# A change to a kernel

A Trainium2 kernel in raw Bass. Each change is traced through the code before it is run; then its result is given, and at the end why.

## The inputs

From the reference program:

~~~python
kernel_name = 'mk_gps_d2_gnn_r16_a80ff8'
~~~

The reference program's inputs, by name, type and shape:

~~~text
x: float32 [6250, 256]
src: int32 [100000]
dst: int32 [100000]
edge_weight: float32 [100000]
L0_gnn_w1: float32 [256, 256]
L0_gnn_gamma1: float32 [256]
L0_gnn_beta1: float32 [256]
L0_gnn_w2: float32 [256, 256]
L0_gnn_eps_weight: float32 [1]
L0_gnn_gamma_h: float32 [256]
L0_gnn_beta_h: float32 [256]
L0_mix_wq: float32 [256, 256]
L0_mix_bq: float32 [256]
L0_mix_wk: float32 [256, 256]
L0_mix_bk: float32 [256]
L0_mix_wv: float32 [256, 256]
L0_mix_bv: float32 [256]
L0_mix_wo: float32 [256, 256]
L0_mix_bo: float32 [256]
L0_ffn_router_w: float32 [32, 256]
L0_ffn_router_b: float32 [32]
L0_ffn_W1: float32 [32, 256, 64]
L0_ffn_b1: float32 [32, 64]
L0_ffn_W2: float32 [32, 64, 256]
L0_ffn_b2: float32 [32, 256]
L1_gnn_W1: float32 [256, 256]
L1_gnn_b1: float32 [256]
L1_gnn_W2: float32 [256, 256]
L1_gnn_b2: float32 [256]
L1_mix_W_qk: float32 [2, 256, 256]
L1_mix_b_qk: float32 [2, 256]
L1_mix_W_v: float32 [256, 256]
L1_mix_b_v: float32 [256]
L1_mix_gamma: float32 [256]
L1_mix_beta: float32 [256]
L1_ffn_W_fx: float32 [256, 512]
L1_ffn_b_fx: float32 [512]
L1_ffn_W_x: float32 [256, 512]
L1_ffn_b_x: float32 [512]
L1_ffn_W_slice: float32 [64, 64]
L1_ffn_b_slice: float32 [64]
L1_ffn_W_q: float32 [64, 64]
L1_ffn_W_k: float32 [64, 64]
L1_ffn_W_v: float32 [64, 64]
L1_ffn_W_out: float32 [512, 256]
L1_ffn_b_out: float32 [256]
L1_ffn_temperature: float32 [1, 8, 1, 1]
~~~

## The kernel

This version passes the check below. Parts that the changes do not touch are left out, as marked.

~~~python
from contextlib import ExitStack
import concourse.bass as bass
from concourse import mybir
F32 = mybir.dt.float32
I32 = mybir.dt.int32
BF16 = mybir.dt.bfloat16
ALU = mybir.AluOpType
ACT = mybir.ActivationFunctionType
AX = mybir.AxisListType
N, E, D = 6250, 100000, 256
P = 128
C = D // P
BODY = 2 * P
FULL = N // BODY
LAST = N - FULL * BODY
NTILE = 2 * FULL + 1
# ... lines 17 to 33 left out
def wait(eng, sem, value, gate=None):
    if isinstance(value, int):
        if value > 0:
            eng.wait_ge(sem, value)
        return
    eng.wait_ge(sem, value)
    if gate is not None:
        eng.sem_inc(gate, 1)
# ... lines 42 to 45 left out
def rows(ap, i, tiles, width=None):
    if len(tiles) == 2:
        return ap[bass.ds(i * BODY, BODY), :].rearrange("(j p) d -> p j d", p=P)
    return ap[FULL * BODY:N, :].rearrange("(j p) d -> p j d", j=1)
def bcast_rows(ap, n):
    return bass.AP(tensor=ap.tensor, offset=ap.offset, ap=[[0, P], [1, n]])
class Kit:
    pass
class Stage:
# ... lines 55 to 64 left out
                def _(pool):
                    for s in self.sems:
                        pool.sem_clear(s)
        self.ctx.close()
    def sem(self, name):
        if name in POOL_DMA:
            return self.pool_dma(name)
        s = self.ctx.enter_context(self.nc.semaphore(name + self.tag))
        self.sems.append(s)
        return s
    def pool_dma(self, name):
        return self.kit.ctx.enter_context(self.nc.semaphore(name + self.tag))
    def sb(self, name, shape, dt=F32):
        return self.ctx.enter_context(self.nc.sbuf_tensor(name + self.tag, shape, dt))
def pe_turn(kit, eng, bank, src, tiles, done):
    for j, w in enumerate(tiles):
        for c in range(C):
            ins = eng.transpose(bank[:, c * BODY + j * P:c * BODY + j * P + w],
                                src[0:w, j, c * P:(c + 1) * P], kit.ident[0:w, 0:w])
    ins.then_inc(done, 1)
def halves(ap):
    return ap.rearrange("p (c n) -> p c n", c=C)
# ... lines 87 to 90 left out
        self.first, self.last = n == 0, n == FULL
        self.tiles = (LAST,) if self.last else (P, P)
        self.w, self.k, self.wt = self.tiles[0], len(self.tiles), sum(self.tiles)
def pipeline(eng, *steps):
    for p in range(FULL + 1 + max(lag for _, lag in steps)):
        for step, lag in steps:
            if 0 <= p - lag <= FULL:
                step(Unit(p - lag))
def free(eng, sem, u, step=1, gate=None):
    wait(eng, sem, (u.n - (SLOTS - 1)) * step, gate)
class Slots:
    def __init__(self, st, name, shape, dt=F32, dma=None):
# ... lines 103 to 109 left out
    def load(self, eng, u, src):
        eng.dma_start(self.part(u), rows(src, u.n, u.tiles)).then_inc(self.sem[u.j], 16)
# ... lines 112 to 120 left out
class PipedNorm:
    def __init__(self, st, tag, src, width=D, dma="pool", xn=None):
# ... lines 123 to 127 left out
        self.xn = xn if xn is not None else Slots(st, f"pxn{tag}", [P, 2, width], dma=dma)
# ... lines 129 to 131 left out
    def moments(self, dve, u):
# ... lines 133 to 144 left out
        free(pool, self.xn_done, u, gate=gate)
        pool.tensor_tensor(self.rs[u][0:u.w, 0:u.k], self.ve[u][0:u.w, 0:u.k], self.k.mhalf[0:u.w, 0:u.k], ALU.pow).then_inc(self.rs_done, 1)
    def normalise(self, dve, u):
# ... lines 148 to 154 left out
def stage_setup(nc, kit, a, d):
    k = kit
    with Stage(nc, kit) as st:
# ... lines 158 to 168 left out
        step = st.sem("step")
# ... lines 170 to 174 left out
            def _(sp):
                full, rest = E // GE, E % GE
                even = full - full % 16
                sp.wait_ge(mset, 1)
                for to, name in ((epad_i[:, 0, :], "src"), (epad_i[:, 1, :], "dst"), (eew[:], "edge_weight")):
                    for g, n, w in ((0, even, GE), (even, full - even, GE), (full, 1, rest)):
                        sp.dma_start(to[g:g + n, 0:w].rearrange("g (c e) -> g c e", c=(16 if n == 1 else 1)),
                                     a[name][g * GE:g * GE + n * w].rearrange("(g c e) -> g c e", g=n, c=(16 if n == 1 else 1))).then_inc(eld, 16)
                sp.wait_ge(eld, EDGE_LOADS)
                sp.dma_start(d.dst.rearrange("(g e) -> g e", e=GE), epad_i[0:NG, 1, :]).then_inc(eld, 16)
                sp.wait_ge(eld, EDGE_LOADS + 16)
            @block.scalar
            def _(act):
                def load(dst, src):
                    act.dma_start(dst, src, allow_slow_non_contiguous=True).then_inc(wld, 16)
                    nload[0] += 1
# ... lines 191 to 321 left out
def stage_front(nc, kit, a, d):
    k = kit
    with Stage(nc, kit) as st:
        x = Slots(st, "x", [P, 2, D], dma="sp")
        xnT = Slots(st, "xnT", [P, C, BODY])
# ... lines 327 to 330 left out
        one_done, turned, xnT_done, key_psum, z_done, e_done, kf_done, sum_done, gsp, gpool = (
            st.sem(n) for n in "one_done turned xnT_done key_psum z_done e_done kf_done sum_done gsp gpool".split())
        with nc.Block() as block:
            @block.sync
            def _(sp):
                def load(u):
                    free(sp, nm.xn_done, u, gate=gsp)
                    x.load(sp, u, a["x"])
                pipeline(sp, (load, 0))
            @block.gpsimd
            def _(pool):
                def store(u):
                    wait(pool, nm.xn_done, u.n + 1, gpool)
                    nm.xn.store(pool, u, d.xn, D)
                pipeline(pool, (lambda u: nm.root(pool, u, gpool), 0), (store, 1))
                nm.xn.all_sent(pool)
            @block.vector
            def _(dve):
                for b in nm.xn.buf:
                    dve.memset(b[:, :, D:D + 1], 1.0).then_inc(one_done, 1)
                def moments(u):
                    x.landed(dve, u)
                    nm.moments(dve, u)
                def normalise(u):
# ... lines 355 to 357 left out
                def add_bias(u):
# ... lines 359 to 369 left out
            def _(act):
                def copy_xnT(u):
# ... lines 372 to 375 left out
                def exp(u):
# ... lines 377 to 382 left out
            def _(pe):
                pe.wait_ge(one_done, SLOTS)
                def turn(u):
# ... lines 386 to 395 left out
                def keys(u):
# ... lines 397 to 456 left out
class Side:
    XN = 3
    longest, follows = 1, False
    def __init__(self, st, a, d):
        self.st, self.k, self.a, self.d = st, st.kit, a, d
        self.xnT = st.sb("side_xnT", [P, C, P])
        self.loaded = [st.sem(f"side_loaded{j}") for j in range(self.XN)]
        self.turned, self.xnT_done = st.sem("side_turned"), st.sem("side_xnT_done")
        self.sp, self.act, self.dve, self.pe = (self.move, 0), {2: [(self.copy_xnT, 0)]}, {}, {0: [(self.turn, 0)]}
        self.make()
    def engine(self, sp=None, act=None, dve=None, pe=None):
        self.e_sp, self.e_act, self.e_dve, self.e_pe = sp, act, dve, pe
# ... lines 469 to 472 left out
    def turn(self, i, w):
# ... lines 474 to 478 left out
        ins.then_inc(self.turned, 1)
    def copy_xnT(self, i, w):
        act = self.e_act
        wait(act, self.turned, i + 1)
        wait(act, self.xnT_read, i)
        act.activation(self.xnT[:, :, 0:w], chunks(self.k.bank[2])[:, :, 0:w], ACT.Copy).then_inc(self.xnT_done, 1)
    def sp_end(self, sp):
        pass
class LinearAttention(Side):
    def make(self):
        st = self.st
        self.loads = 2
        self.xn = [st.sb(f"side_xn{j}", [P, D]) for j in range(self.XN)]
# ... lines 492 to 497 left out
        (self.q_psum, self.e_done, self.q_done, self.nrm_psum, self.nr_done, self.qn_done, self.mix_psum,
         self.s_done, self.back, self.half, self.xm_done, self.sent) = (
            st.sem("side_" + n) for n in "q_psum e_done q_done nrm_psum nr_done qn_done mix_psum s_done back half xm_done sent".split())
# ... lines 501 to 504 left out
    def move(self, i, w):
        sp, d = self.e_sp, self.d
        wait(sp, self.xm_done, i - self.XN + 1)
        sp.dma_start(self.xn[self.slot(i)][0:w, :], tile_rows(d.xn, i, w)).then_inc(self.loaded[self.slot(i)], 16)
        sp.dma_start(self.x[self.slot(i)][0:w, :], tile_rows(self.a["x"], i, w)).then_inc(self.loaded[self.slot(i)], 16)
# ... lines 510 to 512 left out
        sp, d, w = self.e_sp, self.d, width(i)
# ... lines 514 to 519 left out
    def query(self, i, w):
        pe, k = self.e_pe, self.k
        wait(pe, self.xnT_done, i + 1)
# ... lines 523 to 527 left out
    def exp(self, i, w):
# ... lines 529 to 548 left out
    def normalise(self, i, w):
# ... lines 550 to 555 left out
        dve.tensor_tensor(q[:, :, 0:w], q[:, :, 0:w], self.nr[:, :, 0:w], ALU.mult).then_inc(self.qn_done, 1)
# ... lines 557 to 564 left out
    def add_bias(self, i, w):
        act, k = self.e_act, self.k
# ... lines 567 to 571 left out
    def turn_back(self, i, w):
        pe, k = self.e_pe, self.k
        wait(pe, self.s_done, i + 1)
        wait(pe, self.half, i)
        for c in range(C):
            ins = pe.transpose(k.bank[6][0:w, c * P:(c + 1) * P], self.s[:, c, 0:w], k.ident[:])
        ins.then_inc(self.back, 1)
    def sum(self, i, w):
        dve, k, j = self.e_dve, self.k, self.slot(i)
        wait(dve, self.back, i + 1)
        self.has_loaded(dve, i)
        wait(dve, self.sent, 16 * i)
        dve.tensor_tensor(self.xm[0:w, :], k.bank[6][0:w, 0:D], self.x[j][0:w, :], ALU.add).then_inc(self.half, 1)
        wait(dve, self.half, i + 1)
        dve.tensor_tensor(self.xm[0:w, :], self.xm[0:w, :], self.xn[j][0:w, :], ALU.add).then_inc(self.xm_done, 1)
# ... lines 587 to 592 stand in the diff
        self.d = d
        self.xn = [st.sb(f"side_xn{j}", [P, 2, D + 1]) for j in range(self.XN)]
        self.loaded = [st.sem(f"side_loaded{j}") for j in range(self.XN)]
        self.xnT = st.sb("side_xnT", [P, C, BODY])
        self.z = st.sb("side_z", [P, 2, D])
        self.h = [chunks(k.wq0[:, c, :]) for c in range(C)]
        self.t = [st.sb(f"side_t{j}", [P, D]) for j in range(self.T)]
        self.stored = [st.sem(f"side_stored{j}") for j in range(self.T)]
        self.A, self.AT, self.qb, self.lam = k.m0, k.wg1, k.ks, st.sb("lam", [P, C, D])
        self.mean_var, self.lam_stat = st.sb("lam_mv", [P, C, 2]), st.sb("lam_stat", [P, C, 6])
        self.rsum, self.dev, self.scl, self.shf = (st.sb("lam_" + n, [P, C]) for n in "rsum dev scl shf".split())
# ... lines 604 to 617 stand in the diff
    def engine(self, sp=None, act=None, dve=None, pe=None):
        self.e_sp, self.e_act, self.e_dve, self.e_pe = sp, act, dve, pe
        if dve is not None:
            for t in self.xn:
# ... lines 622 to 633 stand in the diff
        sp, w = self.e_sp, width(i)
        sp.wait_ge(self.t_done, i + 1)
        sp.dma_start(tile_rows(self.d.t2, i, w), self.t[i % self.T][0:w, :]).then_inc(self.stored[i % self.T], 16)
    def sp_end(self, sp):
        for i in range(NTILE - self.SENT, NTILE):
# ... lines 639 to 663 stand in the diff
                ins = pe.matmul(k.bank[3][0:w, j * D:(j + 1) * D], self.xnT[:, c, j * P:j * P + w], k.wkv1[:, c, 0:D], start=(c == 0), stop=(c == C - 1))
        ins.then_inc(self.k_psum, 1)
    def add_bias(self, u, _):
        if u >= self.KEYS:
            return
        dve, k, tiles = self.e_dve, self.k, self.tiles(u)
# ... lines 670 to 675 stand in the diff
        if u >= self.KEYS:
            return
        act, tiles = self.e_act, self.tiles(u)
        z = self.z[0:tiles[0], 0:len(tiles), :]
        wait(act, self.z_done, u + 1)
        act.activation(z, z, ACT.Exp).then_inc(self.e_done, 1)
    def sum(self, u, _):
        if u >= self.KEYS:
            return
# ... lines 685 to 690 stand in the diff
            for c in range(C):
                ins = pe.matmul(k.bank[4 + c][:, 0:D + 1], self.z[0:w, j, c * P:(c + 1) * P], self.xn[u % self.XN][0:w, j, :], start=(u == 0 and j == 0), stop=last)
        ins.then_inc(self.summed, 1)
    def scale(self, i, w):
        dve, k = self.e_dve, self.k
        at = slice(i * P, i * P + w)
        wait(dve, self.t_psum, i - 1)
        dve.tensor_tensor(self.h[i % 2][:, :, 0:w], k.accT[:, :, at], over_halves(k.dinv[:, at], w), ALU.mult).then_inc(self.scaled, 1)
    def relu(self, i, w):
        act, k, h = self.e_act, self.k, self.h[i % 2]
# ... lines 701 to 704 left out
    def product(self, i, w):
        pe, k = self.e_pe, self.k
        wait(pe, self.h_done, i + 1)
        wait(pe, self.own_done, i)
        for c in range(C):
            ins = pe.matmul(k.bank[6][0:w, 0:D], self.h[i % 2][:, c, 0:w], k.wg2[:, c, :], start=(c == 0), stop=(c == C - 1))
        ins.then_inc(self.t_psum, 1)
    def scale_t(self, i, w):
        act, k = self.e_act, self.k
        wait(act, self.t_psum, i + 1)
        wait(act, self.stored[i % self.T], 16 * (i // self.T))
        wait(act, self.t_turned, i - self.T + 1)
        act.activation(self.t[i % self.T][0:w, :], k.bank[6][0:w, 0:D], ACT.Copy, scale=k.wdeg[0:w, i:i + 1]).then_inc(self.t_done, 1)
    def turn_t(self, i, w):
        pe, k = self.e_pe, self.k
        wait(pe, self.t_done, i + 1)
        for c in range(C):
            ins = pe.transpose(k.bank[6][:, c * P:c * P + w], self.t[i % self.T][0:w, c * P:(c + 1) * P], k.ident[0:w, 0:w])
        ins.then_inc(self.t_turned, 1)
    def own(self, i, w):
        dve, k = self.e_dve, self.k
        wait(dve, self.t_turned, i + 1)
        dve.tensor_copy(k.accT[:, :, i * P:i * P + w], chunks(k.bank[6])[:, :, 0:w]).then_inc(self.own_done, 1)
    def vec(self, ins):
        self.n_vec += 1
        ins.then_inc(self.lam_vec, 1)
        self.e_dve.wait_ge(self.lam_vec, self.n_vec)
    def divide(self):
        dve, k = self.e_dve, self.k
        self.n_vec = 0
        dve.wait_ge(self.summed, self.KEYS)
        for c in range(C):
            self.vec(dve.reciprocal(self.rsum[:, c:c + 1], k.bank[4 + c][:, D:D + 1]))
            self.vec(dve.tensor_scalar(self.A[:, c, :], k.bank[4 + c][:, 0:D], self.rsum[:, c:c + 1], None, ALU.mult))
# ... lines 739 to 745 stand in the diff
        ins.then_inc(self.a_turned, 1)
    def copy_AT(self):
        dve, k = self.e_dve, self.k
        dve.wait_ge(self.a_turned, 1)
        for o in range(C):
            ins = dve.tensor_copy(self.AT[:, o, :], k.bank[2 + o][:, 0:D])
        self.vec(ins)
    def values(self):
        pe, k = self.e_pe, self.k
        pe.wait_ge(self.lam_vec, 5)
        for c in range(C):
            for o in range(C):
                ins = pe.matmul(k.bank[4 + c][:, 0:D], self.AT[:, o, c * P:(c + 1) * P], k.wkv1[:, o, D:2 * D], start=(o == 0), stop=(o == C - 1))
        ins.then_inc(self.lam_psum, 1)
    def moments(self):
        dve, k = self.e_dve, self.k
        dve.wait_ge(self.lam_psum, 1)
        for c in range(C):
            self.vec(dve.tensor_tensor(self.lam[:, c, :], k.bank[4 + c][:, 0:D], k.bkv1[:, D:2 * D], ALU.add))
            self.vec(dve.bn_stats(self.lam_stat[:, c, :], self.lam[:, c, :]))
            self.vec(dve.bn_aggr(self.mean_var[:, c, :], self.lam_stat[:, c, :]))
    def deviation(self):
# ... lines 768 to 770 left out
    def normalise(self):
# ... lines 772 to 780 left out
    def queries(self):
# ... lines 782 to 795 left out
class Slices:
    XN, LG, SENT = 4, 4, 7
    longest, follows = 5, True
    def __init__(self, st, a, d):
        k = self.k = st.kit
        self.d = d
        self.xn = [st.sb(f"side_xn{j}", [P, D]) for j in range(self.XN)]
        self.x = [st.sb(f"side_x{j}", [P, D]) for j in range(self.XN)]
        self.loaded = [st.sem(f"side_loaded{j}") for j in range(self.XN)]
        self.xnT = k.ks[:]
# ... lines 806 to 812 left out
        self.mx = [st.sb(f"side_mx{j}", [P, HEADS]) for j in range(2)]
        self.tot = st.sb("side_tot", [P, HEADS])
        (self.scaled, self.h_done, self.turned2, self.xnT_done, self.mixed, self.x3_half, self.x3_done, self.stat_done, self.mv_done, self.sd_done, self.rs_done,
         self.xn3_done, self.turned3, self.xnT3_done, self.lg_psum, self.lg_done, self.mx_done, self.sub_done, self.e_done,
         self.tot_done, self.sw_done, self.summed, self.sw_turned, self.swT_done) = (
            st.sem("side_" + n) for n in ("scaled h_done turned2 xnT_done mixed x3_half x3_done stat_done mv_done sd_done rs_done "
# ... lines 819 to 823 left out
    def engine(self, sp=None, act=None, dve=None, pe=None):
        self.e_sp, self.e_act, self.e_dve, self.e_pe = sp, act, dve, pe
    def has_loaded(self, eng, i):
        eng.wait_ge(self.loaded[i % self.XN], 32 * (i // self.XN + 1))
# ... lines 828 to 833 left out
    def move(self, i, w):
        sp, d, j = self.e_sp, self.d, i % self.XN
        wait(sp, self.x3_done, i - self.XN + 1)
        sp.dma_start(self.xn[j][0:w, :], tile_rows(d.xn, i, w)).then_inc(self.loaded[j], 16)
        sp.dma_start(self.x[j][0:w, :], tile_rows(d.x2, i, w)).then_inc(self.loaded[j], 16)
# ... lines 839 to 841 left out
        sp, w = self.e_sp, width(i)
# ... lines 843 to 849 left out
    def scale(self, i, w):
# ... lines 851 to 854 left out
    def relu(self, i, w):
# ... lines 856 to 901 left out
    def normalise(self, i, w):
# ... lines 903 to 928 left out
    def below_max(self, i, w):
        dve, k, lg, mx = self.e_dve, self.k, self.lg[i % self.LG], self.mx[i % 2]
# ... lines 931 to 938 left out
    def exp(self, i, w):
# ... lines 940 to 951 left out
    def sums(self, i, w):
        pe, k, lg = self.e_pe, self.k, self.lg[i % self.LG]
        wait(pe, self.sw_done, i + 1)
        last = i == NTILE - 1
# ... lines 956 to 972 left out
def stage_aggregate(nc, kit, a, d, table, side_of, count=False):
# ... lines 974 to 977 left out
    with Stage(nc, kit) as st:
# ... lines 979 to 991 left out
        gsp, gact, gpool, fetched = st.sem("gsp"), st.sem("gact"), st.sem("gpool"), st.pool_dma("fetched")
# ... lines 993 to 1097 left out
        ma, mb = m[0][:, 0, :], m[1][:, 0, :]
# ... lines 1099 to 1196 left out
            def _(sp):
                side.engine(sp=sp)
                def general(eng):
                    general_sp(eng)
                    main_sp(eng)
                either(sp, main_sp, general)
                side.sp_end(sp)
            @block.gpsimd
            def _(pool):
                either(pool, main_pool, general_pool)
            @block.scalar
            def _(act):
                side.engine(act=act)
                def general(eng):
                    general_act(eng)
                    sides(side.act)
                either(act, main_act, general)
            @block.vector
            def _(dve):
                side.engine(dve=dve)
                either(dve, main_dve, general_dve)
            @block.tensor
            def _(pe):
                side.engine(pe=pe)
                either(pe, main_pe, general_pe)
def coefficients(nc, st, kit, stats, gamma, beta, scale, shift, tag):
    mv = st.sb("bmv" + tag, [P, C, 2])
    sd = st.sb("bsd" + tag, [P, C])
    s1, s2, s3 = st.sem("bm" + tag), st.sem("bs" + tag), st.sem("bc" + tag)
# ... lines 1226 to 1240 left out
        def _(act):
            act.wait_ge(s1, 1)
            act.activation(sd[:], mv[:, :, 1], ACT.Sqrt, bias=kit.eps[:]).then_inc(s2, 1)
# ... lines 1244 to 1246 left out
def stage_gnn_first(nc, kit, a, d):
    k = kit
    with Stage(nc, kit) as st:
# ... lines 1250 to 1264 left out
        with nc.Block() as block:
            @block.sync
            def _(sp):
                def first(dst, src):
                    sp.dma_start(dst, src, allow_slow_non_contiguous=True).then_inc(wfirst, 16)
                def load(dst, src):
                    sp.dma_start(dst, src, allow_slow_non_contiguous=True).then_inc(wld, 16)
                    nload[0] += 1
# ... lines 1273 to 1393 left out
def stage_gnn_second(nc, kit, a, d):
    k = kit
    with Stage(nc, kit) as st:
# ... lines 1397 to 1399 left out
        h_done, u_done, kept, stat_done, spread = (st.sem(s) for s in ("h_done", "u_done", "kept", "stat_done", "spread"))
# ... lines 1401 to 1403 left out
            def _(sp):
                for i in range(NBLK):
                    at, w = block_of(i)
                    wait(sp, kept, i - 1)
                    sp.dma_start(nb[i % 2][:, 0:w], bcast_rows(d.deg[1, at:at + w], w)).then_inc(n_loaded[i % 2], 16)
                    if i == 1:
                        sp.dma_start(k.dinv[:, 0:N], bcast_rows(d.deg[0, 0:N], N)).then_inc(spread, 16)
                sp.wait_ge(spread, 16)
            @block.scalar
            def _(act):
                for i in range(NBLK):
                    at, w = block_of(i)
                    wait(act, u_done, i - 1)
                    for c in range(C):
                        ins = act.activation(hT[i % 2][:, c, 0:w], k.accT[:, c, at:at + w], ACT.Relu, bias=k.t1[:, c:c + 1], scale=k.s1[:, c:c + 1])
                    ins.then_inc(h_done, 1)
# ... lines 1420 to 1436 left out
            def _(pe):
                for i in range(NBLK):
                    at, w = block_of(i)
                    wait(pe, h_done, i + 1)
                    wait(pe, kept, i - 1)
                    for o in range(C):
                        for c in range(C):
                            ins = pe.matmul(k.bank[2 * (i % 2) + o][:, 0:w], k.w2T[:, c, o * P:(o + 1) * P], hT[i % 2][:, c, 0:w], start=(c == 0), stop=(c == C - 1))
                    ins.then_inc(u_done, 1)
# ... lines 1446 to 1471 left out
def stage_route(nc, kit, a, d):
    k = kit
    LASTT = NTILE - 1
    with Stage(nc, kit) as st:
# ... lines 1476 to 1482 left out
        with Stage(nc, kit) as sr:
# ... lines 1484 to 1486 left out
            xnT = Slots(sr, "xnT", [P, C, BODY])
            lgall = sr.sb("lgall", wide)
            eq = sr.sb("eq", wide)
            mx = sr.sb("mx", [P, NTILE])
            first = sr.sb("first", [P, NTILE])
# ... lines 1492 to 1495 left out
            ones = sr.sb("ones_h", [P, P], BF16)
# ... lines 1497 to 1504 left out
            r_done, back, x1_done, turned, xnT_done, lg_psum, lg_done, ranked, one_done, placed, counted, slot_done, numbered, tab_done, tab_turned, widened = (
                sr.sem(n) for n in "r_done back x1_done turned xnT_done lg_psum lg_done ranked one_done placed counted slot_done numbered tab_done tab_turned widened".split())
            gpool = sr.sem("gpool")
# ... lines 1508 to 1516 left out
            with nc.Block() as block:
                @block.sync
                def _(sp):
                    def load(u):
                        free(sp, x1_done, u)
                        xm.load(sp, u, d.xm)
# ... lines 1523 to 1544 left out
                def _(act):
                    def relu(u):
# ... lines 1547 to 1550 left out
                    def copy_xnT(u):
# ... lines 1552 to 1634 left out
                def _(pe):
# ... lines 1636 to 1642 left out
                    def turn(u):
# ... lines 1644 to 1676 left out
def stage_experts(nc, kit, a, d, one, rank, tstart, tails):
# ... lines 1678 to 1680 left out
    with Stage(nc, kit) as st:
# ... lines 1682 to 1694 left out
        padded, turned, xT_done, hid, h_done, out_psum, y_done = (st.sem(n) for n in "padded turned xT_done hid h_done out_psum y_done".split())
        pages = d.xs.rearrange("(n p) d -> n p d", p=P)
        def tiles(eng, *steps):
            for p in range(SORTED + max(lag for _, lag in steps)):
                for step, lag in steps:
                    if 0 <= p - lag < SORTED:
                        step(p - lag)
        with nc.Block() as block:
            @block.gpsimd
            def _(pool):
                def load(t):
                    r = t % DEEP
                    tails.landed(pool, t)
                    wait(pool, turned, t - DEEP + 1)
                    x = pool.value_load(k.tile_page[0:1, t:t + 1], min_val=0, max_val=EXPERTS * REGION - 1)
                    pool.dma_start(xt[r][:], pages[bass.ds(x, 1), :, :].rearrange("a p d -> p (a d)")).then_inc(x_loaded[r], 16)
                tiles(pool, (load, 0))
                for j in range(DEEP):
                    pool.wait_ge(x_loaded[j], 16 * (SORTED // DEEP))
            @block.sync
            def _(sp):
                sp.wait_ge(padded, 2 * DEEP)
                def load(t):
                    r = t % DEEP
                    wait(sp, out_psum, t - DEEP + 1)
                    e = sp.value_load(k.tile_expert[0:1, t:t + 1], min_val=0, max_val=EXPERTS - 1)
                    sp.dma_start(w1[r][:, 0:H2 + 1], a["expert_in"][bass.ds(e, 1), :, :].rearrange("a p h -> p (a h)")).then_inc(w_loaded[r], 16)
                    sp.dma_start(w2[r][0:HID + 1, :], a["expert_out"][bass.ds(e, 1), :, :].rearrange("a h d -> h (a d)")).then_inc(v_loaded[r], 16)
                tiles(sp, (load, 0))
            @block.tensor
            def _(pe):
                pe.wait_ge(padded, 2 * DEEP + 2)
                def turn(t):
# ... lines 1728 to 1732 left out
                    ins.then_inc(turned, 1)
# ... lines 1734 to 1749 left out
            def _(dve):
# ... lines 1751 to 1756 left out
                def copy_xT(t):
                    wait(dve, turned, t + 1)
                    wait(dve, hid, t - 1)
                    dve.tensor_copy(xT[t % 2][:], chunks(k.bank[t % 2])).then_inc(xT_done, 1)
                def index(t):
                    wide = [P, NTILE, EXPERTS]
                    if t == 40:
                        dve.tensor_tensor(mine[:], one[:], tstart[:].rearrange("p (a e) -> p a e", a=1).to_broadcast(wide), ALU.mult).then_inc(mine_done, 1)
                    if t == 42:
                        dve.wait_ge(mine_done, 1)
                        dve.tensor_reduce(start[:], mine[:], AX.X, ALU.add).then_inc(start_done, 1)
# ... lines 1768 to 1789 left out
def stage_second_front(nc, kit, a, d):
    k = kit
    with Stage(nc, kit) as st:
        x1 = Slots(st, "x1", [P, 2, D], dma="sp")
        x2 = Slots(st, "x2", [P, 2, D], dma="sp")
# ... lines 1795 to 1804 stand in the diff
                def load(u):
                    free(sp, x2_done, u, gate=gsp)
                    x1.load(sp, u, d.x1)
                def store_x2(u):
                    wait(sp, x2_done, u.n + 1, gsp)
                    x2.store(sp, u, d.x2)
                def store_xn(u):
                    wait(sp, nm.xn_done, u.n + 1, gsp)
                    nm.xn.store(sp, u, d.xn)
                def store_t(u):
                    wait(sp, t_done, u.n + 1, gsp)
                    t.store(sp, u, d.t1)
                pipeline(sp, (load, 0), (store_x2, 3), (store_xn, 4), (store_t, 5))
                t.all_sent(sp)
                x2.all_sent(sp)
                nm.xn.all_sent(sp)
            @block.gpsimd
            def _(pool):
                def gather(u):
                    free(pool, x2_done, u, gate=gpool)
                    for j, w in enumerate(u.tiles):
                        pool.indirect_dma_start(y[j][u][0:w, :], None, d.ys, bass.IndirectOffsetOnAxis(ap=k.slot_i[0:w, 2 * u.n + j:2 * u.n + j + 1], axis=0)).then_inc(y[j].sem[u.j], 16)
                pipeline(pool, (gather, 0), (lambda u: nm.root(pool, u, gpool), 2))
            @block.vector
            def _(dve):
                def add_experts(u):
                    x1.landed(dve, u)
                    x2.sent(dve, u)
                    free(dve, nm.xn_done, u)
                    for j, w in enumerate(u.tiles):
                        y[j].landed(dve, u)
                        ins = dve.tensor_tensor(x2[u][0:w, j, :], x1[u][0:w, j, :], y[j][u][0:w, :], ALU.add)
                    ins.then_inc(x2_done, 1)
                    wait(dve, x2_done, u.n + 1)
                    nm.moments(dve, u)
                def normalise(u):
# ... lines 1841 to 1855 stand in the diff
                    act.activation(k.accT[:, :, bass.ds(u.n * BODY, u.wt)], halves(k.bank[3][:])[:, :, 0:u.wt], ACT.Copy).then_inc(own_done, 1)
                def scale(u):
                    t.sent(act, u)
                    free(act, t_turned, u)
                    wait(act, t_psum, u.n + 1, gact)
                    for j, w in enumerate(u.tiles):
                        ins = act.activation(t[u][0:w, j, :], k.bank[1][0:w, j * D:(j + 1) * D], ACT.Copy, scale=k.wdeg[0:w, bass.ds(u.n * 2 + j, 1)])
                    ins.then_inc(t_done, 1)
                pipeline(act, (copy_xnT, 3), (own, 5), (scale, 4))
            @block.tensor
            def _(pe):
                def turn(u):
                    wait(pe, nm.xn_done, u.n + 1)
                    wait(pe, xnT_done, u.n)
                    pe_turn(k, pe, k.bank[0], nm.xn[u], u.tiles, turned)
                def products(u):
                    wait(pe, xnT_done, u.n + 1)
                    wait(pe, t_done, u.n)
                    for j, w in enumerate(u.tiles):
# ... lines 1875 to 1911 stand in the diff
    NC4 = HS // P
    with Stage(nc, kit) as st:
        Tt = st.sb("Tt", [P, NC4, D + 1])
        T = st.sb("T", [P, C, HS])
        norm = st.sb("norm", [1, HS])
        t_read, t_turned, t_out = st.sem("t_read"), st.sem("t_turned"), st.sem("t_out")
        with nc.Block() as block:
            @block.vector
            def _(dve):
                for c in range(NC4):
                    dve.tensor_copy(Tt[:, c, 0:D], k.bank[3 + c // 2][:, c % 2 * D:(c % 2 + 1) * D])
                dve.tensor_copy(Tt[:, :, D], k.bank[5][:, 0:NC4]).then_inc(t_read, 1)
                dve.wait_ge(t_turned, 1)
                for c in range(C):
                    dve.tensor_copy(T[:, c, :], k.bank[c][:])
                dve.tensor_copy(norm[:], k.bank[2][0:1, :]).then_inc(t_out, 1)
            @block.tensor
            def _(pe):
                pe.wait_ge(t_read, 1)
                for c in range(NC4):
                    for o in range(C):
                        pe.transpose(k.bank[o][:, c * P:(c + 1) * P], Tt[:, c, o * P:(o + 1) * P], k.ident[:])
                    ins = pe.transpose(k.bank[2][0:1, c * P:(c + 1) * P], Tt[:, c, D:D + 1], k.ident[:])
                ins.then_inc(t_turned, 1)
# ... lines 1936 to 1940 left out
        (raw_psum, tok_done, qkv_psum, qk_done, v_done, att_psum, max_done, sub_done, exp_done, tot_done,
         att_turned, atT_done, o_psum, oT_done, m_psum, m_done, moved) = (
            st.sem(n) for n in ("raw_psum tok_done qkv_psum qk_done v_done att_psum max_done sub_done exp_done tot_done "
# ... lines 1944 to 1949 left out
        with nc.Block() as block:
# ... lines 1951 to 1983 left out
            def _(dve):
                dve.wait_ge(raw_psum, 1)
                dve.tensor_scalar(rn[:], by_head(b[1]), 1e-5, None, ALU.add).then_inc(max_done, 1)
                dve.wait_ge(max_done, 1)
                dve.reciprocal(rn[:], rn[:]).then_inc(max_done, 1)
                dve.wait_ge(max_done, 2)
                dve.tensor_tensor(tokT[:], by_head(b[0]), rn[:], ALU.mult).then_inc(tok_done, 1)
# ... lines 1991 to 1993 left out
                dve.tensor_reduce(peak[:], by_head(b[5]), AX.X, ALU.max).then_inc(max_done, 1)
                dve.wait_ge(max_done, 3)
                dve.tensor_tensor(at[:], by_head(b[5]), each(peak), ALU.subtract).then_inc(sub_done, 1)
                dve.wait_ge(exp_done, 1)
                dve.tensor_reduce(tot[:], at[:], AX.X, ALU.add).then_inc(tot_done, 1)
# ... lines 1999 to 2013 left out
            def _(act):
                act.wait_ge(qkv_psum, 2)
                act.activation(kT[:], by_head(b[3]), ACT.Copy).then_inc(qk_done, 1)
                act.wait_ge(qkv_psum, 3)
                act.activation(vv[:], by_head(b[4]), ACT.Copy).then_inc(v_done, 1)
                act.wait_ge(sub_done, 1)
                act.activation(at[:], at[:], ACT.Exp, scale=SDIM ** -0.5).then_inc(exp_done, 1)
            @block.sync
            def _(sp):
                sp.wait_ge(m_done, 1)
                sp.dma_start(k.mout[SLICES:2 * SLICES, :, :], odd[:]).then_inc(moved, 16)
                sp.wait_ge(moved, 16)
def stage_out(nc, kit, a, d, out):
# ... lines 2027 to 2029 left out
    with Stage(nc, kit) as st:
        swT = Slots(st, "swT", [P, 2, HS], dma="sp")
        y = Slots(st, "y", [P, 2, D], dma="pool")
        y_psum, a_done, y_done, gpool = (st.sem(n) for n in "y_psum a_done y_done gpool".split())
        with nc.Block() as block:
            @block.sync
            def _(sp):
                def load(u):
                    free(sp, y_psum, u)
                    at = u.n * BODY
                    if u.last:
                        cut = lambda t: t.rearrange("p (q n) -> p q n", n=P)[:, :, 0:LAST]
                        sp.dma_start(cut(swT[u][:, 0, :]), cut(d.swT[at:at + P, :])).then_inc(swT.sem[u.j], 16)
                    else:
                        sp.dma_start(swT[u][:], d.swT[at:at + BODY, :].rearrange("(j p) n -> p j n", p=P)).then_inc(swT.sem[u.j], 16)
                pipeline(sp, (load, 0))
            @block.gpsimd
            def _(pool):
                def store(u):
                    wait(pool, y_done, u.n + 1, gpool)
                    y.store(pool, u, out)
                pipeline(pool, (store, 0))
                y.all_sent(pool)
# ... lines 2053 to 2067 left out
            def _(pe):
                def product(u):
                    swT.landed(pe, u)
                    wait(pe, a_done, u.n - 3)
                    for j, w in enumerate(u.tiles):
                        for c in range(NC4):
                            ins = pe.matmul(k.bank[4 + u.n % 4][0:w, j * D:(j + 1) * D], swT[u][:, j, c * P:c * P + w], k.mout[:, c, :], start=(c == 0), stop=(c == NC4 - 1))
                    ins.then_inc(y_psum, 1)
                pipeline(pe, (product, 0))
# ... lines 2077 to 2081 left out
        def sb(name, shape, dt=F32):
            return ctx.enter_context(nc.sbuf_tensor(name, shape, dt))
        def dram(name, shape, dt=F32):
            return nc.dram_tensor("d_" + name, shape, dt).ap()
        k.bank = [ctx.enter_context(nc.psum_tensor(f"bank{b}", [P, 512], F32)) for b in range(8)]
        d.xn = dram("xn", [N, D])
# ... lines 2088 to 2098 left out
        k.ident = sb("ident", [P, P])
        k.tri = sb("tri", [P, P])
        k.hmask = sb("hmask", [P, P])
        k.ones = sb("ones", [P, P])
# ... lines 2103 to 2124 left out
        k.s1 = sb("s1", [P, C])
        k.t1 = sb("t1", [P, C])
        k.s2 = sb("s2", [P, C])
# ... lines 2128 to 2145 left out
        stage_aggregate(nc, k, a, d, d.xn, LinearAttention, count=True)
# ... lines 2147 to 2149 left out
        k.wkv1 = sb("wkv1", [P, C, 2 * D])
# ... lines 2151 to 2157 left out
        k.bkv1 = sb("bkv1", [P, 2 * D])
        k.bxs = sb("bxs", [P, 2 * D])
        k.bk1row = sb("bk1row", [P, D])
# ... lines 2161 to 2168 left out
        k.bk1c = sb("bk1c", [P, C])
# ... lines 2170 to 2203 left out
~~~

## The check

Each version is built for the chip and then run in the instruction-level simulator with its race detector on. The run must end, and the outputs must be finite and agree with the reference within bounds. A version can fail by a data race, a semaphore race, a deadlock, NaN or inf, wrong values, a read of memory that it has not written, or a refusal by the build. The simulator fills memory that was never written with NaN and refuses most reads of bytes that still belong to an earlier tile.

## Change 1, to the kernel above

~~~diff
--- before.py
+++ after.py
@@ -587,6 +587,7 @@
 class Between:
     XN, T, SENT = 3, 3, 5
     KEYS = FULL + 1
+    FIRST = KEYS // 2 + 2
     longest, follows = 4, True
     def __init__(self, st, a, d):
         k = self.k = st.kit
@@ -604,14 +605,23 @@
         (self.one, self.turned, self.xnT_done, self.k_psum, self.z_done, self.e_done, self.summed,
          self.scaled, self.h_done, self.t_psum, self.t_done, self.t_turned, self.own_done) = (
             st.sem("side_" + n) for n in "one turned xnT_done k_psum z_done e_done summed scaled h_done t_psum t_done t_turned own_done".split())
+        self.kmax = st.sb("kmax", [P, C, self.KEYS])
+        self.mx, self.mb = st.sb("mx", [P, C]), st.sb("mb", [P, C, P])
+        self.key_psum, self.max_done, self.mx_done, self.mb_done, self.mb_psum, self.shift_done = (
+            st.sem("side_" + n) for n in "key_psum max_done mx_done mb_done mb_psum shift_done".split())
         self.lam_vec, self.a_turned, self.lam_psum, self.dev_done, self.mq_psum = (
             st.sem(n) for n in "lam_vec a_turned lam_psum dev_done mq_psum".split())
-        end = self.KEYS + 1
-        self.pe = {0: [(self.turn, 0)], 2: [(self.turn_t, 3), (self.once(end + 2, self.turn_A), 0), (self.once(end + 4, self.values), 0), (self.once(end + 7, self.queries), 0)],
-                   4: [(self.keys, 0)], 6: [(self.sum, 1)], 10: [(self.product, 2)]}
-        self.act = {0: [(self.scale_t, 3)], 2: [(self.copy_xnT, 0)], 3: [(self.once(end + 5, self.deviation), 0)], 6: [(self.relu, 2)], 13: [(self.exp, 0)]}
-        self.dve = {(0, "b"): [(self.scale, 2), (self.own, 3)],
-                    (1, "a"): [(self.add_bias, 0), (self.once(end + 1, self.divide), 0), (self.once(end + 3, self.copy_AT), 0), (self.once(end + 4, self.moments), 0),
+        first = self.FIRST
+        end = first + self.KEYS + 1
+        self.pe = {0: [(self.max_turn(0), 0), (self.turn, first)],
+                   2: [(self.turn_t, 3), (self.once(end + 2, self.turn_A), 0), (self.once(end + 4, self.values), 0), (self.once(end + 7, self.queries), 0)],
+                   4: [(self.max_keys(0), 0), (self.keys, first)], 6: [(self.sum, first + 1)], 8: [(self.max_turn(1), 0)],
+                   10: [(self.product, 2), (self.once(first - 1, self.spread), 0)], 12: [(self.max_keys(1), 0)]}
+        self.act = {0: [(self.scale_t, 3)], 2: [(self.max_copy(0), 0), (self.copy_xnT, first)], 3: [(self.once(end + 5, self.deviation), 0)], 6: [(self.relu, 2)],
+                    10: [(self.max_copy(1), 0)], 13: [(self.exp, first)]}
+        self.dve = {(0, "a"): [(self.greatest(1), 1), (self.once(first - 1, self.greatest_of_all), 0), (self.once(first, self.shift), 0)],
+                    (0, "b"): [(self.scale, 2), (self.own, 3)],
+                    (1, "a"): [(self.greatest(0), 0), (self.add_bias, first), (self.once(end + 1, self.divide), 0), (self.once(end + 3, self.copy_AT), 0), (self.once(end + 4, self.moments), 0),
                                (self.once(end + 6, self.normalise), 0), (self.once(end + 8, self.copy_mq), 0)]}
     def once(self, at, step):
         return lambda i, w: step() if i == at else None
@@ -622,12 +632,20 @@
                 dve.memset(t[:, :, D:D + 1], 1.0).then_inc(self.one, 1)
     def tiles(self, u):
         return (P, P) if u < FULL else (LAST,)
+    def load(self, n):
+        sp, j, u, before = self.e_sp, n % self.XN, n % self.KEYS, n - self.XN
+        tiles = self.tiles(u)
+        if before >= self.KEYS:
+            wait(sp, self.summed, before - self.KEYS + 1)
+        else:
+            wait(sp, self.turned, before + 1)
+        sp.dma_start(self.xn[j][0:tiles[0], 0:len(tiles), 0:D], rows(self.d.xn, u, tiles)).then_inc(self.loaded[j], 16)
     def move(self, i, w):
-        sp, d = self.e_sp, self.d
-        if i < self.KEYS:
-            tiles, j = self.tiles(i), i % self.XN
-            wait(sp, self.summed, i - self.XN + 1)
-            sp.dma_start(self.xn[j][0:tiles[0], 0:len(tiles), 0:D], rows(d.xn, i, tiles)).then_inc(self.loaded[j], 16)
+        for n in (2 * i, 2 * i + 1):
+            if n < self.KEYS:
+                self.load(n)
+        if 0 <= i - self.FIRST + 1 < self.KEYS:
+            self.load(self.KEYS + i - self.FIRST + 1)
         if i >= self.SENT:
             self.send(i - self.SENT)
     def send(self, i):
@@ -639,25 +657,80 @@
             self.send(i)
         for j in range(self.T):
             sp.wait_ge(self.stored[j], 16 * ((NTILE - 1 - j) // self.T + 1))
+    def turn_unit(self, n, u):
+        pe, k = self.e_pe, self.k
+        pe.wait_ge(self.loaded[n % self.XN], 16 * (n // self.XN + 1))
+        wait(pe, self.xnT_done, n)
+        pe_turn(k, pe, k.bank[2], self.xn[n % self.XN], self.tiles(u), self.turned)
+    def copy_unit(self, n, u):
+        act, size = self.e_act, sum(self.tiles(u))
+        wait(act, self.turned, n + 1)
+        act.activation(self.xnT[:, :, 0:size], halves(self.k.bank[2][:])[:, :, 0:size], ACT.Copy).then_inc(self.xnT_done, 1)
+    def max_turn(self, h):
+        return lambda i, w: self.turn_unit(2 * i + h, 2 * i + h) if 2 * i + h < self.KEYS else None
+    def max_copy(self, h):
+        def step(i, w):
+            u = 2 * i + h
+            if u < self.KEYS:
+                wait(self.e_act, self.key_psum, u)
+                self.copy_unit(u, u)
+        return step
+    def max_keys(self, h):
+        def step(i, w):
+            u = 2 * i + h
+            if u >= self.KEYS:
+                return
+            pe, k, n = self.e_pe, self.k, sum(self.tiles(u))
+            wait(pe, self.xnT_done, u + 1)
+            wait(pe, self.max_done, u)
+            for o in range(C):
+                for c in range(C):
+                    ins = pe.matmul(k.bank[3][:, o * BODY:o * BODY + n], k.wkv1[:, c, o * P:(o + 1) * P], self.xnT[:, c, 0:n], start=(c == 0), stop=(c == C - 1))
+            ins.then_inc(self.key_psum, 1)
+        return step
+    def greatest(self, h):
+        def step(i, w):
+            u = 2 * i + h
+            if u >= self.KEYS:
+                return
+            dve, n = self.e_dve, sum(self.tiles(u))
+            wait(dve, self.key_psum, u + 1)
+            dve.tensor_reduce(self.kmax[:, :, u:u + 1], halves(self.k.bank[3][:])[:, :, 0:n], AX.X, ALU.max).then_inc(self.max_done, 1)
+        return step
+    def greatest_of_all(self):
+        dve, k = self.e_dve, self.k
+        dve.wait_ge(self.max_done, self.KEYS)
+        dve.tensor_reduce(self.mx[:], self.kmax[:], AX.X, ALU.max).then_inc(self.mx_done, 1)
+        dve.wait_ge(self.mx_done, 1)
+        dve.tensor_tensor(self.mx[:], self.mx[:], k.bk1c[:], ALU.add).then_inc(self.mx_done, 1)
+        dve.wait_ge(self.mx_done, 2)
+        for c in range(C):
+            ins = dve.tensor_scalar(self.mb[:, c, :], k.ones[:], self.mx[:, c:c + 1], None, ALU.mult)
+        ins.then_inc(self.mb_done, 1)
+    def spread(self):
+        pe, k = self.e_pe, self.k
+        pe.wait_ge(self.mb_done, 1)
+        for c in range(C):
+            ins = pe.matmul(k.bank[4][:, c * P:(c + 1) * P], self.mb[:, c, :], k.ident[:], start=True, stop=True)
+        ins.then_inc(self.mb_psum, 1)
+    def shift(self):
+        dve, k = self.e_dve, self.k
+        dve.wait_ge(self.mb_psum, 1)
+        dve.tensor_tensor(k.bkv1[:, 0:D], k.bk1row[:], k.bank[4][:, 0:D], ALU.subtract).then_inc(self.shift_done, 1)
     def turn(self, u, _):
-        if u >= self.KEYS:
-            return
-        pe, k = self.e_pe, self.k
-        pe.wait_ge(self.loaded[u % self.XN], 16 * (u // self.XN + 1))
-        wait(pe, self.xnT_done, u)
-        pe_turn(k, pe, k.bank[2], self.xn[u % self.XN], self.tiles(u), self.turned)
+        if u < self.KEYS:
+            self.turn_unit(self.KEYS + u, u)
     def copy_xnT(self, u, _):
-        if u >= self.KEYS:
-            return
-        act, n = self.e_act, sum(self.tiles(u))
-        wait(act, self.turned, u + 1)
-        wait(act, self.k_psum, u)
-        act.activation(self.xnT[:, :, 0:n], halves(self.k.bank[2][:])[:, :, 0:n], ACT.Copy).then_inc(self.xnT_done, 1)
+        if u < self.KEYS:
+            wait(self.e_act, self.key_psum, self.KEYS)
+            wait(self.e_act, self.k_psum, u)
+            self.copy_unit(self.KEYS + u, u)
     def keys(self, u, _):
         if u >= self.KEYS:
             return
         pe, k = self.e_pe, self.k
-        wait(pe, self.xnT_done, u + 1)
+        wait(pe, self.xnT_done, self.KEYS + u + 1)
+        wait(pe, self.max_done, self.KEYS)
         wait(pe, self.z_done, u)
         for j, w in enumerate(self.tiles(u)):
             for c in range(C):
@@ -670,6 +743,7 @@
         w, n = tiles[0], len(tiles)
         wait(dve, self.k_psum, u + 1)
         wait(dve, self.summed, u)
+        dve.wait_ge(self.shift_done, 1)
         dve.tensor_tensor(self.z[0:w, 0:n, :], k.bank[3][0:w, 0:n * D].rearrange("p (j d) -> p j d", d=D),
                           k.bkv1[0:w, 0:D].rearrange("p (a d) -> p a d", a=1).to_broadcast([w, n, D]), ALU.add).then_inc(self.z_done, 1)
     def exp(self, u, _):
@@ -685,6 +759,7 @@
         pe, k = self.e_pe, self.k
         if u == 0:
             pe.wait_ge(self.one, self.XN)
+            pe.wait_ge(self.shift_done, 1)
         wait(pe, self.e_done, u + 1)
         last = u == self.KEYS - 1
         for j, w in enumerate(self.tiles(u)):
@@ -739,7 +814,7 @@
     def turn_A(self):
         pe, k = self.e_pe, self.k
         pe.wait_ge(self.lam_vec, 4)
-        pe.wait_ge(self.xnT_done, self.KEYS)
+        pe.wait_ge(self.xnT_done, 2 * self.KEYS)
         for c in range(C):
             for o in range(C):
                 ins = pe.transpose(k.bank[2 + o][:, c * P:(c + 1) * P], self.A[:, c, o * P:(o + 1) * P], k.ident[:])
@@ -1795,10 +1870,9 @@
         y = [Slots(st, f"y{j}_", [P, D], dma="pool") for j in range(2)]
         xnT = Slots(st, "xnT", [P, C, BODY])
         t = Slots(st, "t", [P, 2, D], dma="sp")
-        kmax = st.sb("kmax", [P, C, FULL + 1])
         nm = PipedNorm(st, "e", x2, dma="sp")
-        x2_done, turned, xnT_done, t_psum, t_done, t_turned, own_done, key_psum, max_done, gsp, gpool, gact, gdve = (
-            st.sem(n) for n in "x2_done turned xnT_done t_psum t_done t_turned own_done key_psum max_done gsp gpool gact gdve".split())
+        x2_done, turned, xnT_done, t_psum, t_done, t_turned, own_done, gsp, gpool, gact = (
+            st.sem(n) for n in "x2_done turned xnT_done t_psum t_done t_turned own_done gsp gpool gact".split())
         with nc.Block() as block:
             @block.sync
             def _(sp):
@@ -1841,15 +1915,12 @@
                     free(dve, turned, u)
                     nm.xn.sent(dve, u)
                     nm.normalise(dve, u)
-                def greatest(u):
-                    wait(dve, key_psum, u.n + 1, gdve)
-                    dve.tensor_reduce(kmax[:, :, bass.ds(u.n, 1)], halves(k.bank[2][:])[:, :, 0:u.wt], AX.X, ALU.max).then_inc(max_done, 1)
-                pipeline(dve, (normalise, 3), (greatest, 5), (add_experts, 2))
+                pipeline(dve, (normalise, 3), (add_experts, 2))
             @block.scalar
             def _(act):
                 def copy_xnT(u):
                     wait(act, turned, u.n + 1)
-                    free(act, key_psum, u)
+                    free(act, t_psum, u)
                     act.activation(xnT[u][:, :, 0:u.wt], halves(k.bank[0][:])[:, :, 0:u.wt], ACT.Copy).then_inc(xnT_done, 1)
                 def own(u):
                     wait(act, t_turned, u.n + 1)
@@ -1875,37 +1946,11 @@
                         for c in range(C):
                             ins = pe.matmul(k.bank[1][0:w, j * D:(j + 1) * D], xnT[u][:, c, j * P:j * P + w], k.wg1[:, c, :], start=(c == 0), stop=(c == C - 1))
                     ins.then_inc(t_psum, 1)
-                    wait(pe, max_done, u.n)
-                    for o in range(C):
-                        for c in range(C):
-                            ins = pe.matmul(k.bank[2][:, o * BODY:o * BODY + u.wt], k.wkv1[:, c, o * P:(o + 1) * P], xnT[u][:, c, 0:u.wt], start=(c == 0), stop=(c == C - 1))
-                    ins.then_inc(key_psum, 1)
                 def turn_t(u):
                     wait(pe, t_done, u.n + 1)
                     wait(pe, own_done, u.n)
                     pe_turn(k, pe, k.bank[3], t[u], u.tiles, t_turned)
                 pipeline(pe, (turn, 3), (turn_t, 5), (products, 4))
-        mx = st.sb("mx", [P, C])
-        mb = st.sb("mb", [P, C, P])
-        s1, s2 = st.sem("s1"), st.sem("s2")
-        with nc.Block() as block:
-            @block.vector
-            def _(dve):
-                dve.tensor_reduce(mx[:], kmax[:], AX.X, ALU.max).then_inc(s1, 1)
-                dve.wait_ge(s1, 1)
-                dve.tensor_tensor(mx[:], mx[:], k.bk1c[:], ALU.add).then_inc(s1, 1)
-                dve.wait_ge(s1, 2)
-                for c in range(C):
-                    ins = dve.tensor_scalar(mb[:, c, :], k.ones[:], mx[:, c:c + 1], None, ALU.mult)
-                ins.then_inc(s1, 1)
-                dve.wait_ge(s2, 1)
-                dve.tensor_tensor(k.bkv1[:, 0:D], k.bk1row[:], k.bank[0][:, 0:D], ALU.subtract).then_inc(s1, 1)
-            @block.tensor
-            def _(pe):
-                pe.wait_ge(s1, 3)
-                for c in range(C):
-                    ins = pe.matmul(k.bank[0][:, c * P:(c + 1) * P], mb[:, c, :], k.ident[:], start=True, stop=True)
-                ins.then_inc(s2, 1)
 def stage_heads(nc, kit, a, d):
     k = kit
     HS = HEADS * SLICES
~~~

### Trace

1. The hunks in order.
- `Between` gains `FIRST = KEYS // 2 + 2`. With N=6250, FULL=24, LAST=106, KEYS=25, NTILE=49, FIRST is 14.
- `__init__`: new SBUF `kmax`, `mx`, `mb`; new semaphores `key_psum` to `shift_done`; new step tables; `end` becomes 40.
- `load` and `move`: `xn` is loaded by a running number n from 0 to 49, slot `n % self.XN` with XN=3. Two units per trip in a first pass, then one per trip in a second.
- New steps `turn_unit`, `copy_unit`, `max_*`, `greatest`, `greatest_of_all`, `spread`, `shift`: banks 2, 3 and 4.
- `turn`, `copy_xnT`, `keys`: offset by KEYS.
- `add_bias` and `sum` gain a wait on `shift_done`; `turn_A` waits for `2 * self.KEYS`.
- `stage_second_front`: the key products, the maximum and the closing block go; `copy_xnT` waits on `t_psum`.

2. First pass of loads. `move` at trip i loads n=2i and 2i+1 for n<25, so trips 0 to 11 load two and trip 12 loads n=24. n=3 waits `turned` ≥ 1, that is, unit 0 was turned out of slot 0. n=24 waits `turned` ≥ 22, after n=21 left slot 0. `turn_unit` waits `loaded[n % 3]` ≥ `16 * (n // 3 + 1)`; each slot has only its own loads on that semaphore, and a load follows the turn of the previous one. These counts are consistent.

3. First-pass PSUM traffic. Bank 2: `turn_unit(n)` waits `xnT_done` ≥ n, so copy n-1 has read it. Does `xnT` get overwritten too early? `max_copy` waits `key_psum` ≥ u, and the key products of u-1 are the reader. Bank 3: `max_keys` waits `max_done` ≥ u. `greatest(1)` runs with lag 1 in place (0,"a"), and `max_keys(0)` of trip i needs `max_done` ≥ 2i, which the lagged step on trip i supplies. No cycle appears in the printed steps: unit 23 is reduced on trip 12, unit 24 in (1,"a") of trip 12.

4. Shift. `greatest_of_all` on trip 13 waits `max_done` ≥ 25, then waits `mx_done` 1 and 2 between its own dependent steps. `spread` on trip 13 waits `mb_done`, writes bank 4; `shift` on trip 14 reads bank 4 and writes `k.bkv1[:, 0:D]`. The VectorE op has a single PSUM input, as the Trainium skill's PSUM page requires. `sum(0)` waits `shift_done` before it writes bank 4, so the bank is free by then. `add_bias` waits `shift_done` before reading `bkv1`.

5. Second-pass loads. On trip i, unit v = i-13 is loaded as n = 25+v, into slot (25+v) % 3. Since 25 % 3 = 1, that is slot (v+1) % 3:
- v=0: n=25, slot 1, waits `turned` ≥ 23.
- v=1: n=26, slot 2, waits `turned` ≥ 24.
- v=2: n=27, slot 0, waits `turned` ≥ 25.
- v=3: n=28, slot 1, waits `summed` ≥ 1.
- v=24: n=49, slot 1.
`turn(u)` calls `turn_unit(25 + u, u)`, which reads `self.xn[n % self.XN]`, slot (u+1) % 3. That agrees with the load.

6. Who else reads `xn` in the second pass? `sum`, whose hunk only adds `pe.wait_ge(self.shift_done, 1)`. Its matmul is unchanged: `self.z[0:w, j, c * P:(c + 1) * P], self.xn[u % self.XN][0:w, j, :]`. For u=0 this reads slot 0, while unit 0 was loaded into slot 1. For u=1 it reads slot 1, while unit 1 is in slot 2. The slot does not match for any u, as KEYS is not a multiple of 3.

7. What is in slot 0 when `sum(0)` reads it? The last load of the first pass was n=24 (106 rows), then n=27 (unit 2) follows. Is the DMA of n=27 ordered with `sum(0)`? Its only slot wait is `turned` ≥ 25, met when unit 24 of the first pass was turned, around trip 12; it does not wait on `summed`. `sum(0)` runs on trip 15 (lag first+1), place 6, and has waited for `one`, `shift_done`, `e_done` ≥ 1. The loads PE has waited on by then are n=25 (`turn(0)`, trip 14) and n=26 (`turn(1)`, trip 15, place 0). The wait on n=27's `loaded[0]` comes only in `turn(2)` on trip 16. So nothing makes n=27 land before `sum(0)`, and nothing holds it until after `sum(0)`: a DMA write and a PE read of `xn[0]` without order.

8. Could another chain order them? SP issues n=27 on trip 15's `move`, followed by `send(10)`. A later `stored` count comes too late: that of `send(10)` is first waited for in `scale_t(13)`, on trip 16, after `sum(0)`. The other direction would need SP to wait for something after `sum(0)`. `send(10)` needs `t_done` ≥ 11, produced around trip 13, before `sum(0)`. No chain closes it.

9. Steady state, u=1: `sum(1)` reads slot 1, where n=28 (unit 3) is written after `summed` ≥ 1, which is the end of `sum(0)`, not `sum(1)`. u=10: `sum(10)` reads slot 1; n=37 (unit 12, slot 1) waits `summed` ≥ 10, which again only covers `sum(9)`. The guard protects the slot of unit v-3, whereas the reader of that slot is `sum(v-2)`. The same race recurs on most units, and the values summed belong to another unit's rows in any case.

10. Remaining places. `keys` waits `xnT_done` ≥ 26+u, `max_done` ≥ 25 and `z_done` ≥ u. `copy_xnT` waits `key_psum` ≥ 25 and `k_psum` ≥ u, covering both readers of `xnT`. `end+8` = 48, the last trip among 49, so `copy_mq` still runs. In `stage_second_front`, `xnT` now has `products` as its only reader, and `free(act, t_psum, u)` waits for it; the removed `kmax` chain leaves no reader there. The SBUF growth in `Between` is about 1.2 KiB per partition; the total cannot be formed.

11. Weighing. Build order and semaphore counts hold, so the run should reach trip 15. There the unchanged index `u % self.XN` makes `sum` read a slot that a load is free to overwrite. The unordered access to `xn[0]` would be met first, on every schedule; wrong sums are the later consequence of the same index. The forecast is a data race.

Verdict before the run: it fails with a data race (chance of passing: 3 in 100).

### Result

The version failed with a data race.

~~~text
RaceCondition: Single-core race (core 0)
READ(side_xn0_10) without proper synchronization with prior op WRITE(side_xn0_10) that updates side_loaded0_10 to 160, but this READ only waited on side_loaded0_10 >= 144 since its last clear or decrement (49 increments before that are not counted). The prior op is SDMA packets on HWDGE queue of SP (qSPDynamicHW) engines 0,1,2,3,4,5,6,7,8,9,10,11,12,13,14,15 (#582 on engine 0).
Prior Instruction I-24924 :  SP DMACopy wait:S[side_turned_10]>=25 out=[dt.float32@side_xn0_10_set:[[514, 128], [257, 2], [1, 256]]] in=[dt.float32@d_xn_set+131072:[[256, 128], [32768, 2], [1, 256]]] queue=qSPDynamicHW mode=Copy oob_is_err=True cce_op=AluOpType.bypass single_packet=False ant_dge_precooked=True  update:S[side_loaded0_10]+=16
Current Instruction I-33070 :  PE Matmult wait:S[side_e_done_10]>=1 out=[dt.float32@bank4_set:[[512, 128], [1, 257]]] in=[dt.float32@side_xn0_10_set:[[514, 128], [1, 257]], dt.float32@side_z_10_set:[[512, 128], [1, 128]]] start_tensor_calc=True stop_tensor_calc=False tile_size=(128, 128) tile_position=(0, 0) 
~~~

## Trying a fix

Steps 6 and 7 found it: I-24924 is load n=27 (unit 2) into `side_xn0_10`, and I-33070 is `sum(0)` reading slot `u % self.XN`, with 144 of 160 counted. `sum` must index by the running number, the slot that the turn and the load guards already use.

~~~diff
--- before.py
+++ after.py
@@ -765,5 +765,5 @@
         for j, w in enumerate(self.tiles(u)):
             for c in range(C):
-                ins = pe.matmul(k.bank[4 + c][:, 0:D + 1], self.z[0:w, j, c * P:(c + 1) * P], self.xn[u % self.XN][0:w, j, :], start=(u == 0 and j == 0), stop=last)
+                ins = pe.matmul(k.bank[4 + c][:, 0:D + 1], self.z[0:w, j, c * P:(c + 1) * P], self.xn[(self.KEYS + u) % self.XN][0:w, j, :], start=(u == 0 and j == 0), stop=last)
         ins.then_inc(self.summed, 1)
     def scale(self, i, w):
~~~

`sum(u)` now reads the slot of load 25+u, whose full count PE awaited in `turn(u)`. The next load there, n=28+u, waits `summed` >= u+1, which is this sum's own increment, posted one trip earlier, so no deadlock arises. The patch adds no count and no space. What remains is a fault hidden after trip 15, in left-out lines or in the late once-steps; the printed counts there agree, so a pass is likely. Chance of passing: 88 in 100.

The patched version passed the check.

The run confirms that the changed index removes the race, and that nothing in the simulated run was hidden behind it; the patched version was not run on a chip. The patch cures the fault: `sum` now reads the slot holding its own unit's rows, and the existing `summed` guard covers that slot. It adds no wait and gives up no overlap and no part of the change. The forecast's caution about left-out lines was a guess.

## Why change 1 failed

The deciding rule comes from the code: every reader of a ring must read the slot that its writer filled for that unit and that its guards protect. Before the change, load, turn and `sum` all used the unit number modulo `self.XN`, so PE's load wait in `turn` and `wait(sp, self.summed, i - self.XN + 1)` covered the slot.

A chip would be harmed: by the code, `sum` multiplies `z` by another unit's rows even where no load overlaps the read.

The trace in hindsight. The forecast was right, by the right cause. Step 6 decided it by setting the unchanged index against the slots of step 5, and step 7 then named the very pair of operations in the message. The source offset confirms the unit: 131072 / 256 = row 512, the first row of unit 2.

Steps 5, 6 and 9 hold when recounted. In step 8, `send(10)` follows the load within `move`, so it could not hold n = 27 back; the conclusion stands.

In the message the load is the prior op, so the run shows one of the two orders that step 7 left open. The trip order throughout the trace, and in the try's argument against a deadlock, rests on the step driver, which is not printed. The wrong sums, the second harm of the same index, are gone from the patched version, whose outputs agree with the reference within bounds.

To carry over. When a change makes a buffer ring run on a new counter, such as a second pass that continues the first pass's count, check every reader's slot index, unchanged lines included, against the new writer index. Where a reader's index leaves out an offset that is not a multiple of the ring's length, both the data and the guards break.
